# A change to a kernel

A Trainium2 kernel in raw Bass. Each change is traced through the code before it is run; then its result is given, and at the end why.

## The inputs

From the reference program:

~~~python
kernel_name = 'mk_adaln_ffn_d2_seqx_r8_23f270'
~~~

The reference program's inputs, by name, type and shape:

~~~text
x: float32 [2, 512, 128]
cond_1024: float32 [2, 128]
mask_Bx1x1xS_ff0: float32 [2, 1, 1, 512]
L0_cond_c_attn_w: float32 [128, 384]
L0_cond_c_attn_b: float32 [384]
L0_cond_c_proj_w: float32 [128, 128]
L0_cond_c_proj_b: float32 [128]
L0_cond_uk_w: float32 [128, 128]
L0_cond_uk_b: float32 [128]
L0_cond_uv_w: float32 [128, 128]
L0_cond_uv_b: float32 [128]
L0_ffn_expert_tokens: float32 [8, 128]
L0_ffn_W1: float32 [8, 128, 512]
L0_ffn_b1: float32 [8, 512]
L0_ffn_W2: float32 [8, 512, 512]
L0_ffn_b2: float32 [8, 512]
L0_ffn_W3: float32 [8, 512, 128]
L0_ffn_b3: float32 [8, 128]
L1_cond_weight: float32 [1, 128, 128, 1]
L1_ffn_gate_w: float32 [128, 8]
L1_ffn_c_fc: float32 [8, 128, 512]
L1_ffn_fc_bias: float32 [8, 1, 512]
L1_ffn_c_proj: float32 [8, 512, 128]
L1_ffn_proj_bias: float32 [8, 1, 128]
~~~

## The kernel

This version passes the check below. Parts that the changes do not touch are left out, as marked.

~~~python
from contextlib import ExitStack
import concourse.bass as bass
from concourse import mybir
ALU = mybir.AluOpType
ACT = mybir.ActivationFunctionType
F32 = mybir.dt.float32
BF16 = mybir.dt.bfloat16
F16 = mybir.dt.float16
I32 = mybir.dt.int32
U32 = mybir.dt.uint32
AX_X = mybir.AxisListType.X
P = 128
B, S, D = 2, 512, 128
R = S // P
H, HD = 16, 8
G = 4
NG = H // G
KC = S // P
E = 8
HID = 512
HC = HID // P
SM_SCALE = float(HD) ** -0.5
MASKED = -30000.0
Q_PART = (0, 0, 1, 1, 0, 2)
K_PART = (0, 1, 0, 1, 2, 0)
PROD_ROWS = len(Q_PART) * HD
MASK_ROW = PROD_ROWS
MAX_ROW = MASK_ROW + 3
ROWS = MAX_ROW + 3
IMG = 32
SLOTS0 = B * S
NB = (2 * B * S + E * (P - 1)) // P
CAP = int(1.25 * B * S * 2 / E)
CT = -(-CAP // P)
LAST = CAP - (CT - 1) * P
ZERO_COLS = 2048
IN_UP = 16.0
W_UP = 128.0
DOWN = 1.0 / (IN_UP * W_UP)
PRODUCTS = ((0, 0), (0, 1), (1, 0))
W_TILES = HC * HC + 2 * HC
W_RING = 4
LEAD = 3
PAIRS = (NB - LEAD - 4) // 2
REST = LEAD + 2 * PAIRS
DUMP1 = E * CAP
ROW_B1, ROW_B2, ROW_FC, ROW_QKV, ROW_PROJ, ROW_UK, ROW_UV, ROW_ET, ROW_IMG = (
    0, E * HC, 2 * E * HC, 3 * E * HC, 3 * E * HC + 3, 3 * E * HC + 4, 3 * E * HC + 5,
    3 * E * HC + 6, 3 * E * HC + 6 + E)
N_ROWS = ROW_IMG + B
def score_units():
    out = []
    for kc in range(KC):
        heads = 1 if kc < 2 else kc if kc == 2 else 4
        out += [(kc, heads, j) for j in range(0, G, heads)]
    return out
UNITS = score_units()
NU = len(UNITS)
P_RING = 8
LAG = 2
def build(nc, x, cond, mask, attn_w, attn_b, proj_w, proj_b, uk_w, uk_b, uv_w, uv_b,
          et, W1, b1, W2, b2, W3, b3, l1w, gate_w, c_fc, fc_b, c_proj, pr_b, out):
    ctx = ExitStack()
    with ctx:
        def dram(name, shape, dt):
            return nc.dram_tensor(name, shape, dt).ap()
        def sem(name):
            return ctx.enter_context(nc.semaphore(name))
# ... lines 69 to 72 left out
        x1_d = dram("x1_slots", (DUMP1 + P, D), F32)
        y1_d = dram("y1_slots", (DUMP1 + P, D), F32)
        def sb(name, shape, dt=F32, stack=ctx):
            return stack.enter_context(nc.sbuf_tensor(name, shape, dt))
        w2_sb = [[[sb(f"w2_sb{k}{m}{q}", [P, E * P], F16) for q in range(2)] for m in range(HC)]
                 for k in range(HC)]
        w_ring = [sb(f"w_ring{n}", [P, E, P]) for n in range(W_RING)]
        x_sb = sb("x_sb", [P, B, R, D])
        a_sb = sb("a_sb", [P, B, R, D])
        a16_sb = sb("a16_sb", [P, B, R, 2, D], F16)
        ident = sb("ident", [P, P])
        identh = sb("identh", [P, P], F16)
        identb = sb("identb", [P, P], BF16)
# ... lines 86 to 125 left out
        with ExitStack() as at:
            with ExitStack() as pre:
                early = sb("early", [P, 4, H, 32], F32, pre)
                hsel, place, onec, vplace = (early[:, n] for n in range(4))
                k32 = sb("k32", [P, B, IMG + S], F32, pre)
                xT = sb("xT", [P, B, S], F32, pre)
                q32 = sb("q32", [P, B, S], F32, pre)
                part = sb("part", [P, 2, 3, IMG + S], BF16, pre)
                wqkv = sb("wqkv", [P, 3 * D], F32, pre)
                zeros = sb("zeros", [P, ZERO_COLS], F32, pre)[:, :]
                res = sb("res", [P, 2, IMG + S], F32, pre)
                lw_sb, sq_sb, uk_sb, uv_sb, ukT, uvT = (
                    sb(n, [P, P], F32, pre)[:, :] for n in ("lw", "sq", "uk", "uv", "ukT", "uvT"))
            p_ring = sb("p_ring", [P, P_RING, S], F32, at)
            o_sb = sb("o_sb", [P, B * NG, S], F32, at)
            qb = sb("qb", [ROWS, 2, G, S], BF16, at)
            kb = sb("kb", [ROWS, 2, G, IMG + S], BF16, at)
            onT = sb("onT", [P, B, R, P], F32, at)
            aT = sb("aT", [P, B, R, P], F32, at)
            rows_sb = sb("rows_sb", [P, D], F32, at)
            vb_bc = sb("vb_bc", [P, D], F32, at)
            proj_sb = sb("proj_sb", [P, D], F32, at)
            cond_bc = sb("cond_bc", [P, B, D], F32, at)
            nrm = sb("nrm", [P, B, 8], F32, at)
            mask_sb = sb("mask_sb", [B, S], F32, at)
            mres = sb("mres", [B, S], F32, at)
            mpart = sb("mpart", [B, 3, S], BF16, at)
            mrowone = sb("mrowone", [H, 3, IMG + S], BF16, at)
            mrowzero = sb("mrowzero", [H, 3, IMG], BF16, at)
            causal_a = sb("causal_a", [P, P], BF16, at)
            causal_b = sb("causal_b", [P, P], BF16, at)
            hmask = sb("hmask", [P, H], F32, at)
            v_sb = sb("v_sb", [P, B, KC, H, HD + 1], F32, at)
            vimg = sb("vimg", [P, B], F32, at)
            kimg_bd = sb("kimg_bd", [P, B, H], F32, at)
            vimg_bd = sb("vimg_bd", [P, B, H, 32], F32, at)
            simg = sb("simg", [P, B, KC, H], F32, at)
            pimg = sb("pimg", [P, 2, S], F32, at)
            mA = sb("mA", [P, B, KC, H], F32, at)
            negm = sb("negm", [P, KC, G], F32, at)
            mr = sb("mr", [P, KC, G], F32, at)
            mp = sb("mp", [P, KC, 3, G], BF16, at)
            mrow = sb("mrow", [3 * G, 2, S], BF16, at)
            qa = sb("qa", [MAX_ROW, 2, G, S], BF16, at)
            ka = sb("ka", [MAX_ROW, 2, G, IMG + S], BF16, at)
            rden = sb("rden", [P, H], F32, at)
            on_sb = sb("on_sb", [P, 2, H, HD], F32, at)
        w1_sb = [[sb(f"w1_sb{m}{q}", [P, E * P], F16) for q in range(2)] for m in range(HC)]
        w3_sb = [[sb(f"w3_sb{k}{q}", [P, E * P], F16) for q in range(2)] for k in range(HC)]
        b3_sb = sb("b3_sb", [P, E * D])
        fc_sb = sb("fc_sb", [P, E, HID])
        cp_sb = sb("cp_sb", [P, E, HC, D])
        prb_sb = sb("prb_sb", [P, E, D])
        back = sb("back", [P, B, R, 2, D])
# ... lines 180 to 187 left out
        tg = sb("tg", [P, 2, CT, D])
        tgT = sb("tgT", [P, 2, CAP])
        hT = sb("hT", [P, 2, HC, CAP])
        z_sb = sb("z_sb", [P, 2, CT, D])
        def sems(names):
            return [sem(n) for n in names.split()]
        (x_in, rows_in, wqkv_in, uk_in, cond_in, mask_in, misc_in, b3_in, w_up, w_hi, w_lo, l1w_in,
         zero_out, const_out) = sems(
            "x_in rows_in wqkv_in uk_in cond_in mask_in misc_in b3_in w_up w_hi w_lo l1w_in "
            "zero_out const_out")
        w_in = [sem(f"w_in{n}") for n in range(W_RING)]
        pool_step, dve_step, act_step, consts, zeroed = sems("pool_step dve_step act_step consts zeroed")
        (xT_done, xT_ready, cols_done, cols_ready, img_done, img_ready, qkv_done, qkv_ready, hi_ready,
         mid_ready, parts_ready, v_done, v_ready, simg_done, simg_ready, vimg_done, vimg_ready,
         var_ready, sqrt_ready, wc_ready, wcT_done, wcT_ready, mask_ready, kbd_ready, vplace_ready) = sems(
# ... lines 203 to 205 left out
        rows_out = [sem(f"rows_out{n}") for n in range(2 * B)]
        krest_out = [sem(f"krest_out{b}") for b in range(B)]
        a_done, a_used, m_parts, s_done, exp_done, pv_done, o_ready, cnt_ready, slot_ready, tab_ready, row0_ready = sems(
            "a_done a_used m_parts s_done exp_done pv_done o_ready cnt_ready slot_ready tab_ready row0_ready")
# ... lines 210 to 228 left out
        def stepper(eng, stepped):
            steps = 0
            def step(ins):
                nonlocal steps
                steps += 1
                ins.then_inc(stepped, 1)
                eng.wait_ge(stepped, steps)
            return step
        groups = B * NG
        def a_pieces(n):
            out = [("score", n, t, hp) for t in range(KC) for hp in range(G // 2)] if n < groups else []
            if 1 <= n <= groups:
                out.insert(2, ("maxT", n - 1))
            return out
        def s_pieces(n):
            return [("s", n, k) for k in range(NU + 1)]
        def chunk_units(kc):
            return [k + 1 for k, u in enumerate(UNITS) if u[0] == kc]
        def b_pieces():
            out = [[] for _ in range(groups + 1)]
            for c in range(groups * KC + 1):
                n, kc = divmod(c, KC)
                if c < groups * KC:
                    units = ([0] if kc == 0 else []) + chunk_units(kc)
                    out[n] += [("s", n, k) for k in units]
                if c:
                    out[n] += [("pv", *divmod(c - 1, KC))]
            out[groups - 1] += out.pop()
            return out
        def tail(b):
            out = [("on", b, 0), ("on", b, 1), ("onT", b, 0), ("on", b, 2), ("onT", b, 1), ("on", b, 3),
                   ("onT", b, 2), ("onT", b, 3)]
            return out + [("aT", b), ("route", b), ("a", b), ("count", b)]
        def merged(one, two):
            at = sorted([((i + 0.5) / len(one), 0, p) for i, p in enumerate(one)]
                        + [((i + 0.5) / len(two), 1, p) for i, p in enumerate(two)], key=lambda q: q[:2])
            return [p for _, _, p in at]
        by_group = b_pieces()
        schedule = []
        for n in range(groups + LAG):
            first = a_pieces(n) if n < groups + 1 else []
            if n == groups + LAG - 1:
                first = first + tail(0)
            schedule += merged(first, by_group[n - LAG] if n >= LAG else [])
        schedule += tail(1) + [("total",)]
        a_order = [p for p in schedule if p[0] not in ("s", "pv")]
        a_at = {p: i for i, p in enumerate(a_order)}
        pair = [ctx.enter_context(nc.psum_tensor(f"pair{n}", [P, 2, 512], F32)) for n in range(2)]
        single = [ctx.enter_context(nc.psum_tensor(f"bank{n}", [P, 512], F32)) for n in range(4, 8)]
        def bank(n):
            return pair[n // 2][:, n % 2, :] if n < 4 else single[n - 4][:, :]
        def a_bank(piece):
            return pair[a_at[piece] % 2]
        def s_index(n, k):
            return n * (NU + 1) + k
        def p_index(n, k):
            return n * NU + k - 1
        def chunk_of(w):
            n, k = divmod(w, NU)
            return n * KC + UNITS[k][0]
        def block_of(j, c):
            return 2 * j + c, c % 2, j + c // 2
        def later(count, least):
            return not isinstance(count, int) or count >= least
        def table(eng, row, first, n):
            _, values = nc.values_load_multi_w_load_instructions(
                tab[0:1, row, bass.ds(first, n)], engines=[eng], min_val=0,
                max_val=(E - 1) if row == 0 else E * SLOTS0 - P,
                skip_runtime_bounds_check_because="the table's values are clamped when it is made")
            return values
        w2_tiles = [(k, m) for k in range(HC) for m in range(HC)]
        def w_tile(n):
            cols_of = lambda c: slice(c * P, (c + 1) * P)
            if n < HC * HC:
                k, m = w2_tiles[n]
                return W2[:, cols_of(k), cols_of(m)], w2_sb[k][m]
            if n < HC * HC + HC:
                return W1[:, :, cols_of(n - HC * HC)], w1_sb[n - HC * HC]
            k = n - HC * HC - HC
            return W3[:, cols_of(k), :], w3_sb[k]
        width = ZERO_COLS // D
# ... lines 310 to 312 left out
        def _(sp):
            sp.dma_start(x_sb[:, :, :, :], x.rearrange("b (p r) d -> p b r d", r=R)).then_inc(x_in, 16)
            for at_row, n, src in (
                    (ROW_B1, E * HC, b1.rearrange("e (c p) -> (e c) p", p=P)),
# ... lines 317 to 323 left out
                    (ROW_IMG, B, cond)):
                sp.dma_start(rows_sb[at_row:at_row + n, :], src).then_inc(rows_in, 16)
            def store_parts(b):
                for i in range(2):
                    n = 2 * b + i
                    sp.wait_ge(parts_ready, n + 1)
                    rows, which = (k_rows_d[b], K_PART) if i else (q_rows_d[b], Q_PART)
                    width = IMG + S if i else S
                    for c, m in enumerate(which):
                        sp.dma_start(rows[c * HD:(c + 1) * HD].rearrange("d h t -> h d t"),
                                     part[:, i, m, 0:width]).then_inc(rows_out[n], 16)
            sp.wait_ge(consts, 1)
            for b in range(B):
                sp.dma_start(q_rows_d[b][MASK_ROW:MAX_ROW].rearrange("r h t -> h r t"),
                             mrowone[:, :, IMG:]).then_inc(krest_out[b], 16)
                sp.dma_start(k_rows_d[b][MAX_ROW:ROWS].rearrange("r h t -> h r t"),
                             mrowone[:, :, :]).then_inc(krest_out[b], 16)
                sp.dma_start(k_rows_d[b][MASK_ROW:MAX_ROW, :, 0:IMG].rearrange("r h t -> h r t"),
                             mrowzero[:, :, :]).then_inc(krest_out[b], 16)
            sp.wait_ge(mask_ready, 1)
            for b in range(B):
# ... lines 345 to 348 left out
            def rows_stored(b):
                sp.wait_ge(rows_out[2 * b], 16 * len(Q_PART))
                sp.wait_ge(rows_out[2 * b + 1], 16 * len(K_PART))
                sp.wait_ge(krest_out[b], 16 * 6)
            def load_a(n):
                b, g = divmod(n, NG)
                if n >= 2:
                    sp.wait_ge(a_done, a_at[("score", n - 2, KC - 1, G // 2 - 1)] + 1)
                sp.dma_start(qa[:, n % 2], q_rows_d[b][:, g * G:(g + 1) * G, :]).then_inc(qka_in[n % 2], 16)
                sp.dma_start(ka[:, n % 2], k_rows_d[b][0:MAX_ROW, g * G:(g + 1) * G, :]
                             ).then_inc(qka_in[n % 2], 16)
            def load_b(n):
                b, g = divmod(n, NG)
                if n >= 2:
                    sp.wait_ge(s_done, s_index(n - 1, 0))
                sp.dma_start(qb[0:MAX_ROW, n % 2], q_rows_d[b][:, g * G:(g + 1) * G, :]
                             ).then_inc(qkb_in[n % 2], 16)
                sp.dma_start(kb[:, n % 2], k_rows_d[b][:, g * G:(g + 1) * G, :]).then_inc(qkb_in[n % 2], 16)
                sp.wait_ge(a_used, a_at[("maxT", n)] + 1)
                for m in range(3):
                    sp.dma_start(qb[MAX_ROW + m:MAX_ROW + m + 1, n % 2], mrow[m * G:(m + 1) * G, n % 2, :]
                                 ).then_inc(qkb_in[n % 2], 16)
# ... lines 371 to 383 left out
            def load_block(j, c, first):
                i, s, _ = block_of(j, c)
                if later(i, 2):
                    sp.wait_ge(tx_done, i - 1)
                sp.dma_start(xg[:, s].rearrange("p q d -> p (q d)"), x0_d[bass.ds(first, P), :]
                             ).then_inc(xg_in[s], 16)
            def store_block(j, c):
                i, s, _ = block_of(j, c)
                sp.wait_ge(y_ready, i + 1)
                sp.dma_start(y0_d[bass.ds(i * P, P), :], y_sb[:, s, :]).then_inc(y_out[s], 16)
# ... lines 394 to 412 left out
            def load_expert(e):
                if e >= 2:
                    sp.wait_ge(tt_done, e - 1)
                whole = e * CAP + (CT - 1) * P
                sp.dma_start(tg[:, e % 2, 0:CT - 1], x1_d[e * CAP:whole, :]
                             .rearrange("(c p) d -> p c d", p=P)).then_inc(tg_in[e % 2], 16)
                sp.dma_start(tg[0:LAST, e % 2, CT - 1], x1_d[whole:whole + LAST, :]
                             ).then_inc(tg_in[e % 2], 16)
            def store_expert(e):
                sp.wait_ge(z_ready, e + 1)
                whole = e * CAP + (CT - 1) * P
                sp.dma_start(y1_d[e * CAP:whole, :].rearrange("(c p) d -> p c d", p=P),
                             z_sb[:, e % 2, 0:CT - 1, :]).then_inc(z_out[e % 2], 16)
                sp.dma_start(y1_d[whole:whole + LAST, :], z_sb[0:LAST, e % 2, CT - 1, :]
                             ).then_inc(z_out[e % 2], 16)
# ... lines 428 to 439 left out
        def _(pool):
# ... lines 441 to 479 left out
            for n in range(E * SLOTS0 // P // width):
                pool.dma_start(x0_clear[n], zeros.bitcast(F16)).then_inc(zero_out, 16)
            x1_clear = x1_d[0:DUMP1].rearrange("(p w) d -> p (w d)", p=P)
            half = DUMP1 // P * D // 2
# ... lines 484 to 487 left out
            def load_weights(n):
                if n >= W_RING:
                    pool.wait_ge(w_lo, n - W_RING + 1)
                pool.dma_start(w_ring[n % W_RING][:, :, :], w_tile(n)[0].rearrange("e p n -> p e n")
                               ).then_inc(w_in[n % W_RING], 16)
            def low_part(n):
                pool.wait_ge(w_hi, n + 1)
                _, (hi, lo) = w_tile(n)
                pool.tensor_tensor(lo[:, :], w_ring[n % W_RING][:, :, :].rearrange("p e n -> p (e n)"),
                                   hi[:, :], ALU.subtract).then_inc(w_lo, 1)
                if n + W_RING < W_TILES:
                    load_weights(n + W_RING)
            for n in range(W_RING):
                load_weights(n)
            for n in range(HC * HC):
                low_part(n)
            def parts16(b, r):
                return a16_sb[:, b, r].rearrange("p q d -> p (q d)")
            def dispatch(b, rows, slots, dst, signal):
                for r in range(R):
                    for k in range(2):
                        pool.indirect_dma_start(
                            dst, bass.IndirectOffsetOnAxis(ap=slots[:, k, b, r:r + 1], axis=0),
                            rows(b, r), None).then_inc(signal, 16)
            pool.wait_ge(slot_ready, 1)
            dispatch(0, parts16, slot0, x0_d, sent0)
            for n in range(HC * HC, W_TILES):
                low_part(n)
            pool.dma_start(b3_sb[:, :], b3.rearrange("e d -> (e d)").partition_broadcast(P)
                           ).then_inc(b3_in, 16)
            pool.wait_ge(slot_ready, 2)
            dispatch(1, parts16, slot0, x0_d, sent0)
            pool.wait_ge(a_used, len(a_order))
            pool.dma_start(fc_sb[:, :, :], c_fc.rearrange("e p n -> p e n")).then_inc(l1w_in, 16)
            pool.dma_start(cp_sb[:, :, :, :], c_proj.rearrange("e (c p) n -> p e c n", p=P)
                           ).then_inc(l1w_in, 16)
            pool.dma_start(prb_sb[:, :, :].rearrange("p e d -> p (e d)"),
                           pr_b.rearrange("e o d -> (e o d)").partition_broadcast(P)).then_inc(l1w_in, 16)
            def collect(slots, src, signals):
                for b in range(B):
                    for r in range(R):
                        for k in range(2):
                            pool.indirect_dma_start(
                                back[:, b, r, k, :], None, src,
                                bass.IndirectOffsetOnAxis(ap=slots[:, k, b, r:r + 1], axis=0)
                            ).then_inc(signals[b * R + r], 16)
# ... lines 534 to 544 left out
        def _(act):
            act.dma_start(wqkv[:, :], attn_w).then_inc(wqkv_in, 16)
            act.dma_start(uk_sb, uk_w).then_inc(uk_in, 16)
            act.dma_start(uv_sb, uv_w).then_inc(uk_in, 16)
            act.dma_start(vb_bc[:, :], attn_b[2 * D:3 * D].partition_broadcast(P)).then_inc(misc_in, 16)
            act.dma_start(lw_sb, l1w.rearrange("a o i c -> (a o) (i c)")).then_inc(cond_in, 16)
            for b in range(B):
                act.dma_start(cond_bc[:, b, :], cond[b].partition_broadcast(P)).then_inc(cond_in, 16)
            act.dma_start(mask_sb[:, :], mask.rearrange("b i j s -> (b i j) s")).then_inc(mask_in, 16)
            act.dma_start(proj_sb[:, :], proj_w).then_inc(misc_in, 16)
            act.dma_start(projb_bc[:, :], proj_b.partition_broadcast(P)).then_inc(misc_in, 16)
            act.dma_start(gate_sb[:, :], gate_w).then_inc(misc_in, 16)
            act.wait_ge(var_ready, 1)
            act.activation(nrm[:, :, 2], nrm[:, :, 1], ACT.Sqrt).then_inc(sqrt_ready, 1)
            for n in range(2 * B):
                b, i = divmod(n, 2)
                w = IMG + S if i else S
                src = k32[:, b, :] if i else q32[:, b, :]
                act.wait_ge(qkv_ready, n + 1)
                if n >= 2:
                    act.wait_ge(rows_out[n - 2], 16 * len(Q_PART))
                act.copy(part[:, i, 0, 0:w], src).then_inc(hi_ready, 1)
                act.wait_ge(mid_ready, n + 1)
                act.copy(part[:, i, 1, 0:w], res[:, i, 0:w]).then_inc(act_step, 1)
            def high_part(n):
                act.wait_ge(w_in[n % W_RING], 16 * (n // W_RING + 1))
                tile = w_ring[n % W_RING][:, :, :].rearrange("p e n -> p (e n)")
                act.activation(tile, tile, ACT.Copy, scale=W_UP).then_inc(w_up, 1)
                act.wait_ge(w_up, n + 1)
                act.copy(w_tile(n)[1][0][:, :], tile).then_inc(w_hi, 1)
            act.wait_ge(zero_out, 16 * n_clear)
            act.wait_ge(parts_ready, 2 * B)
            for piece in schedule:
                if piece[0] != "s":
                    continue
                _, n, k = piece
                v = s_index(n, k)
                if v % 4 == 1 and v // 4 < HC * HC:
                    high_part(v // 4)
                act.wait_ge(s_done, v + 1)
                if k == 0:
                    if n >= 2:
                        act.wait_ge(pv_done, (n - 2) * KC + 1)
                    act.activation(pimg[:, n % 2, :], bank(4 + v % 3), ACT.Exp).then_inc(exp_done, 1)
                    continue
                w = p_index(n, k)
                if w >= P_RING:
                    act.wait_ge(pv_done, chunk_of(w - P_RING) + 1)
                kc, heads, _ = UNITS[k - 1]
                width = heads * (S - kc * P)
                act.activation(p_ring[:, w % P_RING, 0:width], bank(4 + v % 3)[:, 0:width], ACT.Exp
                               ).then_inc(exp_done, 1)
            act.wait_ge(pv_done, groups * KC)
            for n in range(HC * HC, HC * HC + HC):
                high_part(n)
            act.wait_ge(a_done, a_at[("on", B - 1, R - 1)] + 1)
            for n in range(HC * HC + HC, W_TILES):
                high_part(n)
            def hidden_units(i, e, got, to, bias_row, done):
                for c in range(HC):
                    ins = act.activation(to[:, c * P:(c + 1) * P], got[:, c * P:(c + 1) * P], ACT.Gelu,
                                         bias=cols[:, bass.ds(e * HC + (bias_row + c), 1)], scale=DOWN)
                ins.then_inc(done, 1)
            def gelu1(j, c, e):
                i, s, _ = block_of(j, c)
                act.wait_ge(mm1_done, i + 1)
                if later(i, 1):
                    act.wait_ge(h1_ready, i)
                hidden_units(i, e, bank(1 + s), h32[:, 0], ROW_B1, gelu1_done)
            def gelu2(j, c, e):
                i, s, _ = block_of(j, c)
                act.wait_ge(mm2_done, i + 1)
                if later(i, 1):
                    act.wait_ge(h2_ready, i)
                hidden_units(i, e, bank(3 + s), h32[:, 1], ROW_B2, gelu2_done)
            act.wait_ge(tab_ready, 1)
            act.wait_ge(a_used, len(a_order))
            of = table(mybir.EngineType.Activation, 0, 0, LEAD + 1)
            gelu1(0, 0, of[0])
# ... lines 624 to 647 left out
        def _(pe):
# ... lines 649 to 701 left out
            def score(n, t, hp):
                b, g = divmod(n, NG)
                pe.wait_ge(qka_in[n % 2], 32 * (n // 2 + 1))
                n_keys = (t + 1) * P
                for i in range(2):
                    j = 2 * hp + i
                    to = a_bank(("score", n, t, hp))[:, i, :]
                    mm(to[:, 0:n_keys], qa[:, n % 2, j, t * P:(t + 1) * P],
                       ka[:, n % 2, j, IMG:IMG + n_keys], start=True, stop=False)
                    ins = mm(to[:, t * P:n_keys], identb[:, :], causal_a[:, :], start=False, stop=True)
                return ins
# ... lines 713 to 750 left out
            for piece in schedule:
# ... lines 752 to 758 left out
                if a_at[piece] >= 2:
                    pe.wait_ge(a_used, a_at[piece] - 1)
                to = a_bank(piece)[:, 0, :]
                if kind == "score":
# ... lines 763 to 767 left out
                        ins = tr(to[0:3 * G, t * P:(t + 1) * P], mp[:, t, :, :].rearrange("p m h -> p (m h)"),
                                 identb[:, :])
                elif kind == "on":
                    b, r = arg
                    pe.wait_ge(o_ready, (b + 1) * NG)
                    for g in range(NG):
                        ins = tr(to[:, g * P:(g + 1) * P], o_sb[:, b * NG + g, r::R], ident[:, :])
                elif kind == "onT":
                    b, r = arg
                    pe.wait_ge(a_used, a_at[("on", b, r)] + 1)
                    ins = tr(to[:, 0:P], on_sb[:, r % 2].rearrange("p h d -> p (h d)"), ident[:, :])
                elif kind == "aT":
                    b, = arg
                    pe.wait_ge(misc_in, 64)
                    pe.wait_ge(a_used, a_at[("onT", b, R - 1)] + 1)
                    ins = mm(to, proj_sb[:, :], onT[:, b].rearrange("p r q -> p (r q)"), start=True, stop=True)
                elif kind == "a":
# ... lines 785 to 788 left out
                elif kind == "route":
                    b, = arg
                    pe.wait_ge(a_used, a_at[("aT", b)] + 1)
                    for r in range(R):
                        ins = mm(to[:, r * E:(r + 1) * E], aT[:, b, r, :], cols[:, ROW_ET:ROW_ET + E],
# ... lines 794 to 804 left out
            def transpose_x(j, c):
                i, s, turn = block_of(j, c)
                pe.wait_ge(xg_in[s], 16 * (turn + 1))
                if later(i, 1):
                    pe.wait_ge(xgT_ready, i)
                to = bank(0).bitcast(F16)
                for q in range(2):
                    ins = tr(to[:, q * P:(q + 1) * P], xg[:, s, q, :], identh[:, :])
                ins.then_inc(tx_done, 1)
            def first_layer(j, c, e):
                i, s, _ = block_of(j, c)
                pe.wait_ge(xgT_ready, i + 1)
                if later(i, 2):
                    pe.wait_ge(gelu1_done, i - 1)
                for m in range(HC):
                    for n, (wq, xq) in enumerate(PRODUCTS):
                        ins = mm(bank(1 + s)[:, m * P:(m + 1) * P], w1_sb[m][wq][:, bass.ds(e * P, P)],
                                 xgT[:, s, xq, :], start=(n == 0), stop=(n == len(PRODUCTS) - 1))
                ins.then_inc(mm1_done, 1)
            def second_layer(j, c, e):
                i, s, _ = block_of(j, c)
                pe.wait_ge(h1_ready, i + 1)
                if later(i, 2):
                    pe.wait_ge(gelu2_done, i - 1)
                for m in range(HC):
                    for k in range(HC):
                        for n, (wq, hq) in enumerate(PRODUCTS):
                            ins = mm(bank(3 + s)[:, m * P:(m + 1) * P], w2_sb[k][m][wq][:, bass.ds(e * P, P)],
                                     h1[:, s, hq, k * P:(k + 1) * P], start=(k == 0 and n == 0),
                                     stop=(k == HC - 1 and n == len(PRODUCTS) - 1))
                ins.then_inc(mm2_done, 1)
            def third_layer(j, c, e):
                i, s, _ = block_of(j, c)
                pe.wait_ge(h2_ready, i + 1)
                if later(i, 1):
                    pe.wait_ge(y_ready, i)
                for k in range(HC):
                    for n, (wq, hq) in enumerate(PRODUCTS):
                        ins = mm(bank(5)[:, 0:D], h2[:, s, hq, k * P:(k + 1) * P],
                                 w3_sb[k][wq][:, bass.ds(e * P, P)], start=(k == 0 and n == 0),
                                 stop=(k == HC - 1 and n == len(PRODUCTS) - 1))
                ins.then_inc(mm3_done, 1)
            pe.wait_ge(tab_ready, 1)
            pe.wait_ge(a_used, len(a_order))
            pe.wait_ge(w_lo, W_TILES - HC)
            of = table(mybir.EngineType.PE, 0, 0, LEAD + 1)
            transpose_x(0, 0)
            transpose_x(0, 1)
            first_layer(0, 0, of[0])
            for i in range(LEAD):
                transpose_x(0, i + 2)
                first_layer(0, i + 1, of[i + 1])
                second_layer(0, i, of[i])
                if i == 0:
                    pe.wait_ge(w_lo, W_TILES)
                if i:
                    third_layer(0, i - 1, of[i - 1])
            with pe.Fori(0, PAIRS) as j:
                of = table(mybir.EngineType.PE, 0, 2 * j + (LEAD - 1), 4)
                for n in range(2):
                    transpose_x(j, LEAD + n + 2)
# ... lines 866 to 900 left out
            def transpose_t(e):
                pe.wait_ge(tg_in[e % 2], 32 * (e // 2 + 1))
                if e >= 2:
                    pe.wait_ge(tgT_ready, e - 1)
                for c in range(CT):
                    k = P if c < CT - 1 else LAST
                    ins = tr(bank(e % 2)[:, c * P:c * P + k], tg[0:k, e % 2, c, :], ident[0:k, 0:k])
                ins.then_inc(tt_done, 1)
            def hidden(e):
                pe.wait_ge(tgT_ready, e + 1)
                for c in range(HC):
                    n = e * HC + c
                    if n >= 2:
                        pe.wait_ge(hT_ready, n - 1)
                    mm(bank(2 + c % 2)[:, 0:CAP], fc_sb[:, e, c * P:(c + 1) * P], tgT[:, e % 2, :],
                       start=True, stop=True).then_inc(fc_done, 1)
            def project(e):
                pe.wait_ge(hT_ready, (e + 1) * HC)
                if e >= 2:
                    pe.wait_ge(z_ready, e - 1)
                for t in range(CT):
                    k = P if t < CT - 1 else LAST
                    for c in range(HC):
                        ins = mm(bank(4 + e % 2)[0:k, t * P:t * P + D], hT[:, e % 2, c, t * P:t * P + k],
                                 cp_sb[:, e, c, :], start=(c == 0), stop=(c == HC - 1))
                ins.then_inc(z_done, 1)
# ... lines 927 to 937 left out
        def _(dve):
# ... lines 939 to 961 left out
            copy(ukT, bank(2)[:, P:2 * P])
            copy(uvT, bank(2)[:, 2 * P:3 * P]).then_inc(cols_ready, 1)
            dve.wait_ge(cols_ready, 1)
            def qkv(n):
                b, i = divmod(n, 2)
                dve.wait_ge(qkv_done, n + 1)
                if i == 0:
                    ts(q32[:, b, :], bank(4 + n), cols[:, ROW_QKV:ROW_QKV + 1], SM_SCALE, ALU.add, ALU.mult
                       ).then_inc(qkv_ready, 1)
                else:
                    ts(k32[:, b, IMG:], bank(4 + n), cols[:, ROW_QKV + 1:ROW_QKV + 2], None, ALU.add
                       ).then_inc(qkv_ready, 1)
            def residue(n):
                b, i = divmod(n, 2)
                w = IMG + S if i else S
                src = k32[:, b, :] if i else q32[:, b, :]
                dve.wait_ge(hi_ready, n + 1)
                tt(res[:, i, 0:w], src, part[:, i, 0, 0:w], ALU.subtract).then_inc(mid_ready, 1)
            def last_part(n):
                b, i = divmod(n, 2)
                w = IMG + S if i else S
                dve.wait_ge(act_step, n + 1)
                tt(part[:, i, 2, 0:w], res[:, i, 0:w], part[:, i, 1, 0:w], ALU.subtract
                   ).then_inc(parts_ready, 1)
            qkv(0)
            dve.wait_ge(img_done, 1)
            dve.memset(k32[:, :, 0:IMG], 0.0)
            step(ts(vimg[:, :], bank(3)[:, B:2 * B], cols[:, ROW_UV:ROW_UV + 1], None, ALU.add))
            step(ts(k32[:, :, 0], bank(3)[:, 0:B], cols[:, ROW_UK:ROW_UK + 1], None, ALU.add))
# ... lines 991 to 1033 left out
            def maxima(n):
                b, g = divmod(n, NG)
                mine = slice(g * G, (g + 1) * G)
                dve.wait_ge(a_used, a_at[("score", n, KC - 1, G // 2 - 1)] + 1)
                if n:
                    dve.wait_ge(a_done, a_at[("maxT", n - 1)] + 1)
                step(tt(mr[:, :, :], mA[:, b, :, mine], simg[:, b, :, mine], ALU.max))
                step(ts(negm[:, :, :], mr[:, :, :], -1.0, None, ALU.mult))
                step(copy(mp[:, :, 0, :], negm[:, :, :]))
                step(tt(mr[:, :, :], negm[:, :, :], mp[:, :, 0, :], ALU.subtract))
                step(copy(mp[:, :, 1, :], mr[:, :, :]))
                tt(mp[:, :, 2, :], mr[:, :, :], mp[:, :, 1, :], ALU.subtract).then_inc(m_parts, 1)
            def choose(b):
                for r in range(R):
                    ins = dve.max(top_v[:, b, r, :], lg[:, b, r, :])
                step(ins)
                for r in range(R):
                    ins = dve.max_index(top_i[:, b, r, :], top_v[:, b, r, :], lg[:, b, r, :])
                step(ins)
                step(copy(top_f[:, b, :, 0:2], top_i[:, b, :, 0:2]))
                for k in range(2):
                    ins = tt(oh[:, k, b], iota_e[:, :, :], top_f[:, b, :, k:k + 1].broadcast_to([P, R, E]),
                             ALU.is_equal)
                step(ins)
            for piece in schedule:
                kind, *arg = piece
                if kind == "s":
                    continue
                if kind == "pv":
                    n, kc = arg
                    if kc == KC - 1:
                        dve.wait_ge(pv_done, (n + 1) * KC)
                        copy(o_sb[:, n, :], bank(7)).then_inc(o_ready, 1)
                    continue
                dve.wait_ge(a_done, a_at[piece] + 1)
                got = a_bank(piece)
                flat = got[:, 0, :]
                if kind == "score":
                    n, t, hp = arg
# ... lines 1073 to 1077 left out
                elif kind == "maxT":
                    n, = arg
                    if n >= 2:
                        dve.wait_ge(qkb_in[n % 2], 80 * (n // 2))
                    copy(mrow[:, n % 2, :], flat.bitcast(BF16)[0:3 * G, 0:S]).then_inc(a_used, 1)
                elif kind == "on":
                    b, r = arg
                    view = flat.rearrange("p (h c) -> p h c", c=32)
                    dve.wait_ge(a_used, a_at[piece])
                    step(dve.reciprocal(rden[:, :], view[:, :, HD]))
                    tt(on_sb[:, r % 2], view[:, :, 0:HD],
# ... lines 1089 to 1164 left out
            def copy_x(j, c):
                i, s, _ = block_of(j, c)
                dve.wait_ge(tx_done, i + 1)
                if later(i, 2):
                    dve.wait_ge(mm1_done, i - 1)
                copy(xgT[:, s].rearrange("p q n -> p (q n)"), bank(0).bitcast(F16)[:, 0:2 * P]
                     ).then_inc(xgT_ready, 1)
            def split_1(j, c):
                i, s, _ = block_of(j, c)
                dve.wait_ge(gelu1_done, i + 1)
                if later(i, 2):
                    dve.wait_ge(mm2_done, i - 1)
                ts(h1[:, s, 0, :], h32[:, 0], IN_UP, None, ALU.mult).then_inc(hi1_ready, 1)
                dve.wait_ge(hi1_ready, i + 1)
                dve.scalar_tensor_tensor(out=h1[:, s, 1, :], in0=h32[:, 0], scalar=IN_UP, in1=h1[:, s, 0, :],
                                         op0=ALU.mult, op1=ALU.subtract).then_inc(h1_ready, 1)
            def split_2(j, c):
                i, s, _ = block_of(j, c)
                dve.wait_ge(gelu2_done, i + 1)
                if later(i, 2):
                    dve.wait_ge(mm3_done, i - 1)
                ts(h2[:, s, 0, :], h32[:, 1], IN_UP, None, ALU.mult).then_inc(hi2_ready, 1)
                dve.wait_ge(hi2_ready, i + 1)
                dve.scalar_tensor_tensor(out=h2[:, s, 1, :], in0=h32[:, 1], scalar=IN_UP, in1=h2[:, s, 0, :],
                                         op0=ALU.mult, op1=ALU.subtract).then_inc(h2_ready, 1)
            def result(j, c, e):
                i, s, turn = block_of(j, c)
                dve.wait_ge(mm3_done, i + 1)
                if later(i, 2):
                    dve.wait_ge(y_out[s], 16 * turn)
                dve.scalar_tensor_tensor(out=y_sb[:, s, :], in0=bank(5)[:, 0:D], scalar=DOWN,
                                         in1=b3_sb[:, bass.ds(e * D, D)], op0=ALU.mult, op1=ALU.add
                                         ).then_inc(y_ready, 1)
            dve.wait_ge(tab_ready, 1)
            dve.wait_ge(b3_in, 16)
            of = table(mybir.EngineType.DVE, 0, 0, LEAD)
            copy_x(0, 0)
            copy_x(0, 1)
            split_1(0, 0)
            for i in range(LEAD):
# ... lines 1205 to 1272 left out
            def copy_t(e):
                dve.wait_ge(tt_done, e + 1)
                if e >= 2:
                    dve.wait_ge(fc_done, (e - 1) * HC)
                copy(tgT[:, e % 2, :], bank(e % 2)[:, 0:CAP]).then_inc(tgT_ready, 1)
            def add_bias(e):
                dve.wait_ge(z_done, e + 1)
                if e >= 2:
                    dve.wait_ge(z_out[e % 2], 32 * (e // 2))
                got = bank(4 + e % 2)
                tt(z_sb[:, e % 2, 0:CT - 1, :], got[:, 0:(CT - 1) * D].rearrange("p (c d) -> p c d", d=D),
                   prb_sb[:, e:e + 1, :].broadcast_to([P, CT - 1, D]), ALU.add)
                tt(z_sb[0:LAST, e % 2, CT - 1, :], got[0:LAST, (CT - 1) * D:CT * D], prb_sb[0:LAST, e, :],
                   ALU.add).then_inc(z_ready, 1)
# ... lines 1287 to 1302 left out
_INS = ['x', 'cond_1024', 'mask_Bx1x1xS_ff0', 'L0_cond_c_attn_w', 'L0_cond_c_attn_b', 'L0_cond_c_proj_w',
# ... lines 1304 to 1307 left out
_OUTS = [((B, S, D), 'float32')]
def kernel(**inputs):
# ... lines 1310 to 1315 left out
    for name in _INS:
        a = _np.ascontiguousarray(inputs[name])
        arrays[f"in_{name}_dram"] = a
        args.append(nc.dram_tensor(f"in_{name}_dram", a.shape, _mybir.dt.from_np(a.dtype), kind="ExternalInput").ap())
    for i, (shape, dtype) in enumerate(_OUTS):
        dt = _mybir.dt.from_np(_np.dtype(dtype))
        args.append(nc.dram_tensor(f"out_{i}_dram", shape, dt, kind="ExternalOutput").ap())
# ... lines 1323 to 1326 left out
~~~

## The check

Each version is built for the chip and then run in the instruction-level simulator with its race detector on. The run must end, and the outputs must be finite and agree with the reference within bounds. A version can fail by a data race, a semaphore race, a deadlock, NaN or inf, wrong values, a read of memory that it has not written, or a refusal by the build. The simulator fills memory that was never written with NaN and refuses most reads of bytes that still belong to an earlier tile.

## Change 1, to the kernel above

~~~diff
--- before.py
+++ after.py
@@ -39,6 +39,7 @@
 DOWN = 1.0 / (IN_UP * W_UP)
 PRODUCTS = ((0, 0), (0, 1), (1, 0))
 W_TILES = HC * HC + 2 * HC
+W_EARLY = HC * HC + HC
 W_RING = 4
 LEAD = 3
 PAIRS = (NB - LEAD - 4) // 2
@@ -57,6 +58,7 @@
 UNITS = score_units()
 NU = len(UNITS)
 P_RING = 8
+O_RING = 6
 LAG = 2
 def build(nc, x, cond, mask, attn_w, attn_b, proj_w, proj_b, uk_w, uk_b, uv_w, uv_b,
           et, W1, b1, W2, b2, W3, b3, l1w, gate_w, c_fc, fc_b, c_proj, pr_b, out):
@@ -76,6 +78,7 @@
             return stack.enter_context(nc.sbuf_tensor(name, shape, dt))
         w2_sb = [[[sb(f"w2_sb{k}{m}{q}", [P, E * P], F16) for q in range(2)] for m in range(HC)]
                  for k in range(HC)]
+        w1_sb = [[sb(f"w1_sb{m}{q}", [P, E * P], F16) for q in range(2)] for m in range(HC)]
         w_ring = [sb(f"w_ring{n}", [P, E, P]) for n in range(W_RING)]
         x_sb = sb("x_sb", [P, B, R, D])
         a_sb = sb("a_sb", [P, B, R, D])
@@ -130,28 +133,34 @@
                 k32 = sb("k32", [P, B, IMG + S], F32, pre)
                 xT = sb("xT", [P, B, S], F32, pre)
                 q32 = sb("q32", [P, B, S], F32, pre)
-                part = sb("part", [P, 2, 3, IMG + S], BF16, pre)
+                part = sb("part", [P, 2 * B, 3, IMG + S], BF16, pre)
                 wqkv = sb("wqkv", [P, 3 * D], F32, pre)
+                mask_sb = sb("mask_sb", [B, S], F32, pre)
+                mres = sb("mres", [B, S], F32, pre)
+                mpart = sb("mpart", [B, 3, S], BF16, pre)
+                mrowone = sb("mrowone", [H, 3, IMG + S], BF16, pre)
+                mrowzero = sb("mrowzero", [H, 3, IMG], BF16, pre)
+                vb_bc = sb("vb_bc", [P, D], F32, pre)
+                cond_bc = sb("cond_bc", [P, B, D], F32, pre)
                 zeros = sb("zeros", [P, ZERO_COLS], F32, pre)[:, :]
                 res = sb("res", [P, 2, IMG + S], F32, pre)
                 lw_sb, sq_sb, uk_sb, uv_sb, ukT, uvT = (
                     sb(n, [P, P], F32, pre)[:, :] for n in ("lw", "sq", "uk", "uv", "ukT", "uvT"))
             p_ring = sb("p_ring", [P, P_RING, S], F32, at)
-            o_sb = sb("o_sb", [P, B * NG, S], F32, at)
+            o_sb = sb("o_sb", [P, O_RING, S], F32, at)
             qb = sb("qb", [ROWS, 2, G, S], BF16, at)
             kb = sb("kb", [ROWS, 2, G, IMG + S], BF16, at)
             onT = sb("onT", [P, B, R, P], F32, at)
             aT = sb("aT", [P, B, R, P], F32, at)
+            pimg = sb("pimg", [P, 2, S], F32, at)
+            mrow = sb("mrow", [3 * G, 2, S], BF16, at)
+            on_sb = sb("on_sb", [P, 2, H, HD], F32, at)
+            mA = sb("mA", [P, B, KC, H], F32, at)
+            qa = sb("qa", [MAX_ROW, 2, G, S], BF16, at)
+            ka = sb("ka", [MAX_ROW, 2, G, IMG + S], BF16, at)
             rows_sb = sb("rows_sb", [P, D], F32, at)
-            vb_bc = sb("vb_bc", [P, D], F32, at)
             proj_sb = sb("proj_sb", [P, D], F32, at)
-            cond_bc = sb("cond_bc", [P, B, D], F32, at)
             nrm = sb("nrm", [P, B, 8], F32, at)
-            mask_sb = sb("mask_sb", [B, S], F32, at)
-            mres = sb("mres", [B, S], F32, at)
-            mpart = sb("mpart", [B, 3, S], BF16, at)
-            mrowone = sb("mrowone", [H, 3, IMG + S], BF16, at)
-            mrowzero = sb("mrowzero", [H, 3, IMG], BF16, at)
             causal_a = sb("causal_a", [P, P], BF16, at)
             causal_b = sb("causal_b", [P, P], BF16, at)
             hmask = sb("hmask", [P, H], F32, at)
@@ -160,17 +169,10 @@
             kimg_bd = sb("kimg_bd", [P, B, H], F32, at)
             vimg_bd = sb("vimg_bd", [P, B, H, 32], F32, at)
             simg = sb("simg", [P, B, KC, H], F32, at)
-            pimg = sb("pimg", [P, 2, S], F32, at)
-            mA = sb("mA", [P, B, KC, H], F32, at)
             negm = sb("negm", [P, KC, G], F32, at)
             mr = sb("mr", [P, KC, G], F32, at)
             mp = sb("mp", [P, KC, 3, G], BF16, at)
-            mrow = sb("mrow", [3 * G, 2, S], BF16, at)
-            qa = sb("qa", [MAX_ROW, 2, G, S], BF16, at)
-            ka = sb("ka", [MAX_ROW, 2, G, IMG + S], BF16, at)
             rden = sb("rden", [P, H], F32, at)
-            on_sb = sb("on_sb", [P, 2, H, HD], F32, at)
-        w1_sb = [[sb(f"w1_sb{m}{q}", [P, E * P], F16) for q in range(2)] for m in range(HC)]
         w3_sb = [[sb(f"w3_sb{k}{q}", [P, E * P], F16) for q in range(2)] for k in range(HC)]
         b3_sb = sb("b3_sb", [P, E * D])
         fc_sb = sb("fc_sb", [P, E, HID])
@@ -191,9 +193,9 @@
         z_sb = sb("z_sb", [P, 2, CT, D])
         def sems(names):
             return [sem(n) for n in names.split()]
-        (x_in, rows_in, wqkv_in, uk_in, cond_in, mask_in, misc_in, b3_in, w_up, w_hi, w_lo, l1w_in,
+        (x_in, rows_in, wqkv_in, uk_in, cond_in, mask_in, misc_in, b3_in, w_up, w_hi, w_lo, w3_lo, l1w_in,
          zero_out, const_out) = sems(
-            "x_in rows_in wqkv_in uk_in cond_in mask_in misc_in b3_in w_up w_hi w_lo l1w_in "
+            "x_in rows_in wqkv_in uk_in cond_in mask_in misc_in b3_in w_up w_hi w_lo w3_lo l1w_in "
             "zero_out const_out")
         w_in = [sem(f"w_in{n}") for n in range(W_RING)]
         pool_step, dve_step, act_step, consts, zeroed = sems("pool_step dve_step act_step consts zeroed")
@@ -267,7 +269,7 @@
         schedule = []
         for n in range(groups + LAG):
             first = a_pieces(n) if n < groups + 1 else []
-            if n == groups + LAG - 1:
+            if n == groups - 1:
                 first = first + tail(0)
             schedule += merged(first, by_group[n - LAG] if n >= LAG else [])
         schedule += tail(1) + [("total",)]
@@ -331,7 +333,7 @@
                     width = IMG + S if i else S
                     for c, m in enumerate(which):
                         sp.dma_start(rows[c * HD:(c + 1) * HD].rearrange("d h t -> h d t"),
-                                     part[:, i, m, 0:width]).then_inc(rows_out[n], 16)
+                                     part[:, n, m, 0:width]).then_inc(rows_out[n], 16)
             sp.wait_ge(consts, 1)
             for b in range(B):
                 sp.dma_start(q_rows_d[b][MASK_ROW:MAX_ROW].rearrange("r h t -> h r t"),
@@ -499,7 +501,7 @@
                     load_weights(n + W_RING)
             for n in range(W_RING):
                 load_weights(n)
-            for n in range(HC * HC):
+            for n in range(W_EARLY):
                 low_part(n)
             def parts16(b, r):
                 return a16_sb[:, b, r].rearrange("p q d -> p (q d)")
@@ -511,11 +513,9 @@
                             rows(b, r), None).then_inc(signal, 16)
             pool.wait_ge(slot_ready, 1)
             dispatch(0, parts16, slot0, x0_d, sent0)
-            for n in range(HC * HC, W_TILES):
-                low_part(n)
+            pool.wait_ge(slot_ready, 2)
             pool.dma_start(b3_sb[:, :], b3.rearrange("e d -> (e d)").partition_broadcast(P)
                            ).then_inc(b3_in, 16)
-            pool.wait_ge(slot_ready, 2)
             dispatch(1, parts16, slot0, x0_d, sent0)
             pool.wait_ge(a_used, len(a_order))
             pool.dma_start(fc_sb[:, :, :], c_fc.rearrange("e p n -> p e n")).then_inc(l1w_in, 16)
@@ -561,11 +561,9 @@
                 w = IMG + S if i else S
                 src = k32[:, b, :] if i else q32[:, b, :]
                 act.wait_ge(qkv_ready, n + 1)
-                if n >= 2:
-                    act.wait_ge(rows_out[n - 2], 16 * len(Q_PART))
-                act.copy(part[:, i, 0, 0:w], src).then_inc(hi_ready, 1)
+                act.copy(part[:, n, 0, 0:w], src).then_inc(hi_ready, 1)
                 act.wait_ge(mid_ready, n + 1)
-                act.copy(part[:, i, 1, 0:w], res[:, i, 0:w]).then_inc(act_step, 1)
+                act.copy(part[:, n, 1, 0:w], res[:, i, 0:w]).then_inc(act_step, 1)
             def high_part(n):
                 act.wait_ge(w_in[n % W_RING], 16 * (n // W_RING + 1))
                 tile = w_ring[n % W_RING][:, :, :].rearrange("p e n -> p (e n)")
@@ -579,7 +577,7 @@
                     continue
                 _, n, k = piece
                 v = s_index(n, k)
-                if v % 4 == 1 and v // 4 < HC * HC:
+                if v % 4 == 1 and v // 4 < W_EARLY:
                     high_part(v // 4)
                 act.wait_ge(s_done, v + 1)
                 if k == 0:
@@ -595,11 +593,11 @@
                 act.activation(p_ring[:, w % P_RING, 0:width], bank(4 + v % 3)[:, 0:width], ACT.Exp
                                ).then_inc(exp_done, 1)
             act.wait_ge(pv_done, groups * KC)
-            for n in range(HC * HC, HC * HC + HC):
-                high_part(n)
             act.wait_ge(a_done, a_at[("on", B - 1, R - 1)] + 1)
-            for n in range(HC * HC + HC, W_TILES):
-                high_part(n)
+            for n in range(W_EARLY, W_TILES):
+                act.wait_ge(w_in[n % W_RING], 16 * (n // W_RING + 1))
+                tile = w_ring[n % W_RING][:, :, :].rearrange("p e n -> p (e n)")
+                act.activation(w_tile(n)[1][0][:, :], tile, ACT.Copy, scale=W_UP).then_inc(w_hi, 1)
             def hidden_units(i, e, got, to, bias_row, done):
                 for c in range(HC):
                     ins = act.activation(to[:, c * P:(c + 1) * P], got[:, c * P:(c + 1) * P], ACT.Gelu,
@@ -771,7 +769,7 @@
                     b, r = arg
                     pe.wait_ge(o_ready, (b + 1) * NG)
                     for g in range(NG):
-                        ins = tr(to[:, g * P:(g + 1) * P], o_sb[:, b * NG + g, r::R], ident[:, :])
+                        ins = tr(to[:, g * P:(g + 1) * P], o_sb[:, (b * NG + g) % O_RING, r::R], ident[:, :])
                 elif kind == "onT":
                     b, r = arg
                     pe.wait_ge(a_used, a_at[("on", b, r)] + 1)
@@ -846,7 +844,7 @@
                 ins.then_inc(mm3_done, 1)
             pe.wait_ge(tab_ready, 1)
             pe.wait_ge(a_used, len(a_order))
-            pe.wait_ge(w_lo, W_TILES - HC)
+            pe.wait_ge(w_lo, W_EARLY)
             of = table(mybir.EngineType.PE, 0, 0, LEAD + 1)
             transpose_x(0, 0)
             transpose_x(0, 1)
@@ -856,7 +854,7 @@
                 first_layer(0, i + 1, of[i + 1])
                 second_layer(0, i, of[i])
                 if i == 0:
-                    pe.wait_ge(w_lo, W_TILES)
+                    pe.wait_ge(w3_lo, HC)
                 if i:
                     third_layer(0, i - 1, of[i - 1])
             with pe.Fori(0, PAIRS) as j:
@@ -976,12 +974,12 @@
                 w = IMG + S if i else S
                 src = k32[:, b, :] if i else q32[:, b, :]
                 dve.wait_ge(hi_ready, n + 1)
-                tt(res[:, i, 0:w], src, part[:, i, 0, 0:w], ALU.subtract).then_inc(mid_ready, 1)
+                tt(res[:, i, 0:w], src, part[:, n, 0, 0:w], ALU.subtract).then_inc(mid_ready, 1)
             def last_part(n):
                 b, i = divmod(n, 2)
                 w = IMG + S if i else S
                 dve.wait_ge(act_step, n + 1)
-                tt(part[:, i, 2, 0:w], res[:, i, 0:w], part[:, i, 1, 0:w], ALU.subtract
+                tt(part[:, n, 2, 0:w], res[:, i, 0:w], part[:, n, 1, 0:w], ALU.subtract
                    ).then_inc(parts_ready, 1)
             qkv(0)
             dve.wait_ge(img_done, 1)
@@ -1063,7 +1061,9 @@
                     n, kc = arg
                     if kc == KC - 1:
                         dve.wait_ge(pv_done, (n + 1) * KC)
-                        copy(o_sb[:, n, :], bank(7)).then_inc(o_ready, 1)
+                        if n >= O_RING:
+                            dve.wait_ge(a_done, a_at[("on", (n - O_RING) // NG, R - 1)] + 1)
+                        copy(o_sb[:, n % O_RING, :], bank(7)).then_inc(o_ready, 1)
                     continue
                 dve.wait_ge(a_done, a_at[piece] + 1)
                 got = a_bank(piece)
@@ -1195,6 +1195,12 @@
                 dve.scalar_tensor_tensor(out=y_sb[:, s, :], in0=bank(5)[:, 0:D], scalar=DOWN,
                                          in1=b3_sb[:, bass.ds(e * D, D)], op0=ALU.mult, op1=ALU.add
                                          ).then_inc(y_ready, 1)
+            for n in range(W_EARLY, W_TILES):
+                dve.wait_ge(w_hi, n + 1)
+                _, (hi, lo) = w_tile(n)
+                dve.scalar_tensor_tensor(out=lo[:, :], in0=w_ring[n % W_RING][:, :, :].rearrange(
+                    "p e n -> p (e n)"), scalar=W_UP, in1=hi[:, :], op0=ALU.mult, op1=ALU.subtract
+                    ).then_inc(w3_lo, 1)
             dve.wait_ge(tab_ready, 1)
             dve.wait_ge(b3_in, 16)
             of = table(mybir.EngineType.DVE, 0, 0, LEAD)
~~~

### Trace

1. The hunks, in order.
 - Constants `W_EARLY` (16+4 = 20) and `O_RING = 6`.
 - `w1_sb` moves above `w_ring`, out of the region shared with attention.
 - `part` grows to `2 * B` slots. `mask_sb`, `mres`, `mpart`, `mrowone`, `mrowzero`, `vb_bc`, `cond_bc` move to `pre`. `o_sb` shrinks to 6 slots. `pimg`, `mrow`, `on_sb`, `mA`, `qa`, `ka` move up in `at`.
 - New semaphore `w3_lo`.
 - `tail(0)` moves from schedule round 9 to round 7.
 - SP reads `part[:, n, ...]`.
 - Pool does 20 low parts first, drops the other four, and issues the `b3_sb` DMA after `slot_ready` 2.
 - ACT writes `part[:, n]` without the `rows_out` wait, does 20 tiles early, and makes the W3 high parts in one activation.
 - PE reads `o_sb` modulo 6 and waits `w_lo` 20 and `w3_lo` 4.
 - DVE uses `part[:, n]`, guards the `o_sb` ring, and makes the W3 low parts.

2. Space. Bytes per partition, counted from the start of the shared region. `at` now ends near 89640, where it was 105896. `w1_sb` adds 16384 below it, so the attention peak rises by 128 bytes. The later tenants end at the same absolute address as before, because `w1_sb` only moved below the shared base. The printed ones (`w3_sb` 16384, `b3_sb` 4096, `fc_sb` 16384, `cp_sb` 16384, `prb_sb` 4096, `back` 8192, `tg` to `z_sb` 18944) reach 84480 even without the left-out buffers. Those left-out buffers include xg, xgT, h32, h1, h2 and y_sb, about 15 KiB. The later peak is unchanged. Space likely closes.

3. Layout of `pre`: early 0-8192, k32 to 12544, xT to 16640, q32 to 20736, part to 33792, wqkv to 35328, mask_sb to 37376, mres to 39424, mpart to 42496, mrowone to 45760, mrowzero to 45952, vb_bc to 46464, cond_bc to 47488, zeros to 55680, res to 60032, six small tensors to 63104.
 Layout of `at`: p_ring 0-16384, o_sb to 28672, qb to 36864, kb to 45568, onT to 49664, aT to 53760, pimg to 57856, mrow to 59904, on_sb to 60928, mA to 61440, qa to 69632, ka to 78336.

4. Does `load_a(0)` write qa over uk, uv, ukT, uvT (61056-63104) too early? SP first needs rows of b = 0, so `parts_ready` 2. That needs `residue(1)` over k32, whose image column is written after `dve.wait_ge(img_done, 1)`. PE has used those tensors by then. Closed, provided `rows_stored(0)` precedes it, as its name says; the call is left out.

5. Does pimg (53760-57856) hit zeros and res? ACT has `act.wait_ge(zero_out, 16 * n_clear)` and `act.wait_ge(parts_ready, 2 * B)` before its first exp. `last_part(3)`, the last reader of res, is what gives `parts_ready` 4. Closed. mrow over res is written by DVE at `maxT` 0, after DVE's own last read, with `step` waits between. mA over sq and uk is written after `a_done`. Closed.

6. qb slot 0 (28672-32768) lies on part slots 2 and 3. kb slot 0 (36864-41216) lies on mres and mpart. DMA reads of these for b = 1 are covered by `rows_stored(1)`. Does that call come before `load_b(0)`? The SP call order is left out. The passing layout gives partial evidence: part was at 20736-27264 under o_sb slot 2 (20480-22528), which DVE wrote for group 2. A race-free version therefore needed the b = 1 stores finished by about `load_b(2)`. Also res lay under the old qb/kb, so `parts_ready` 4 had to precede `load_b(0)`, which likely puts `store_parts(1)` ahead of it. A `rows_stored(1)` call beside it is plausible, but not shown. This stays open as the main risk.

7. wqkv (33792-35328) lies in qb slot 1 (32768-36864). `load_b(1)` is issued after `load_b(0)` passes `sp.wait_ge(a_used, a_at[("maxT", n)] + 1)`. PE is then inside the schedule, past its projections if these stand in its prologue. mrowone under kb slot 1 depends on `krest_out`, as in step 6. vb_bc, cond_bc and zeros lie under onT, aT and pimg, written late.

8. part split. For n = 0..3, ACT writes slot n parts 0 and 1, DVE writes part 2, SP reads `part[:, n]`. All agree with `n = 2 * b + i`. Could res[0] be overwritten by `residue(2)` before use? It waits `hi_ready` 3, which ACT gives only after its own mid copy 0. The Trainium skill states that ACT is strict FIFO. The old ACT wait on `rows_out[0]` required `last_part(0)` before `residue(2)` in DVE order, and that order is untouched; what now proves the read complete is `qkv_ready` 3, which DVE's `qkv(2)` gives after `last_part(0)` and ACT waits for before it gives `hi_ready` 3. Closed.

9. Schedule. `pv(3,3)` sits first in `by_group[4]`, so round 6. `tail(0)` in round 7 waits `o_ready` 4, already produced. Round 8 has the single A piece `maxT(7)`; round 9 has an empty list, and `merged` never divides by its length. Bank parity and the `a_used` waits for single pieces come from `a_at`, which is rebuilt. `load_b(7)` waits for `maxT(7)`, now behind `tail(0)`, and `tail(0)` needs nothing of group 7's qb. No cycle.

10. o_sb ring. Groups 0-5 take slots 0-5. Group 6 takes slot 0 and group 7 slot 1, after `a_done` of `("on", 0, 3)`, with (6-6)//4 = (7-6)//4 = 0. That piece is in round 7 and the writes are in round 9, so DVE does not wait for later PE work. `tail(1)` reads (4+g)%6 = 4, 5, 0, 1. Correct. Slots 2-5 over part slots 0-2: group 5's write follows `load_a(5)`, after the b = 1 rows are stored. Closed.

11. Weights. NU = 4+4+2+1 = 11, so v runs to 95. The last early tile is at v = 77, giving 20 calls. Pool's `low_part(16..19)` issues loads 20-23 into slots 0-3, and ACT's W3 loop waits `w_in` 96. `w_hi` reaches 24. ACT writes hi = fp16(128·w) and leaves the ring unscaled; DVE forms 128·w - hi, matching the old pair. Nothing overwrites the ring. fp32 and fp16 SBUF operands are the same kind DVE already uses in `split_1`.

12. W3 occupies 0-16384, exactly p_ring. ACT writes after `pv_done` of all groups and DVE after `w_hi` n+1. PE waits `w3_lo` 4 before its first `third_layer`, and `w_lo` 20 before W1 and W2. ACT's W3 loop needs no later DVE work, so DVE's waits end. Closed.

13. b3_sb (16384-20480) lies on o_sb slots 0 and 1, which `tail(1)` reads for groups 6 and 7. The DMA now follows `slot_ready` 2, which comes from b = 1's counting after its `on` pieces; the increment is left out, but it depends on routing that needs them. fc_sb, cp_sb and prb_sb follow `a_used` of all pieces. Closed.

14. Weighing. No printed line shows a fault. The riskiest access is `load_b(0)` into qb and kb over part and mpart. It closes through `sp.wait_ge(rows_out[2 * b + 1], 16 * len(K_PART))` and `sp.wait_ge(krest_out[b], 16 * 6)` if `rows_stored(1)` precedes it. Were it later, a data race would be met first. The forecast is a pass.

Verdict before the run: it passes the check (chance of passing: 77 in 100).

### Result

The version passed the check.

## Why change 1 passed

A near version failed with a data race:

~~~text
RaceCondition: Single-core race (core 0)
WRITE(o_sb) without proper synchronization with prior op WRITE(b3_sb) that updates b3_in to 16, but this WRITE only waited on b3_in >= 0. The prior op is SDMA packets on SWDGE queue 0 (qPoolDynamic) engines 0,1,2,3,4,5,6,7,8,9,10,11,12,13,14,15 (#40 on engine 0).
Prior Instruction I-537 :  PL DMACopy out=[dt.float32@b3_sb_set:[[1024, 128], [1, 1024]]] in=[dt.float32@in_L0_ffn_b3_dram_set:[[0, 128], [1, 1024]]] queue=qPoolDynamic mode=Copy oob_is_err=True cce_op=AluOpType.bypass single_packet=False ant_dge_precooked=False  update:S[b3_in]+=16
[cut]
~~~

From that version to this one:

~~~diff
--- before.py
+++ after.py
@@ -514,7 +514,7 @@
             pool.wait_ge(slot_ready, 1)
             dispatch(0, parts16, slot0, x0_d, sent0)
+            pool.wait_ge(slot_ready, 2)
             pool.dma_start(b3_sb[:, :], b3.rearrange("e d -> (e d)").partition_broadcast(P)
                            ).then_inc(b3_in, 16)
-            pool.wait_ge(slot_ready, 2)
             dispatch(1, parts16, slot0, x0_d, sent0)
             pool.wait_ge(a_used, len(a_order))
~~~

The easiest place to break was the shared memory of `b3_sb` and the shrunken `o_sb`. By the printed sizes both start 16384 bytes into the shared region. `b3_sb` takes 4096 bytes, which are `o_sb` slots 0 and 1. With `O_RING = 6`, DVE writes those slots again for groups 6 and 7 in the last merged round. `tail(0)` now ends in the round `groups - 1`, so `slot_ready` 1 likely comes before those copies (its increment is left out).

The near version issued the `b3_sb` DMA straight after `dispatch(0, ...)`, behind `pool.wait_ge(slot_ready, 1)` but ahead of `pool.wait_ge(slot_ready, 2)`. The message names that pair: WRITE(o_sb) not ordered after WRITE(b3_sb), since the writer "only waited on b3_in >= 0". DVE waits for `b3_in` only after the whole schedule.

This version puts `pool.wait_ge(slot_ready, 2)` ahead of the DMA. That count belongs to batch 1, whose `on` pieces wait `pe.wait_ge(o_ready, (b + 1) * NG)` and read slots 4, 5, 0, 1, so both the copies and the reads of slots 0 and 1 are over. The rule is in the code and the message: memory under a new name may be written only after the old name's last access.

On a chip. No chip run of this version is shown, and a pass in the simulator leaves that open.

The trace in hindsight. The forecast was right. Step 13 decided it: it put `b3_sb` on `o_sb` slots 0 and 1 and closed it with `slot_ready` 2. It named the reads by `tail(1)` but not the DVE writes of groups 6 and 7 that the message shows; the same wait covers both.

Step 9 is false in "`pv(3,3)` sits first in `by_group[4]`": five `s` pieces (k = 0 and the four units of chunk 0) come before it. It is still in round 6, so the conclusion stands.

Step 6 rested on left-out SP calls. The pass settles in the simulator the doubt over `load_b(0)` on `part` and `mpart`. Steps 4, 7 and 13 also leaned on left-out lines.

To carry over. When a ring is shrunk and a schedule piece moves earlier, check every DMA into memory that overlaps the ring's reused slots: the semaphore count it waits for must come after the last write and the last read of those slots, not just after the piece that moved.
